# Second early chunk in the attention mix: widening the running-max head start and re-ordering TensorE work between the scores and the mixing loop

A Trainium2 kernel in raw Bass, reviewed for correctness before it was run.

## The reference

~~~python
import numpy as np
import jax
import jax.numpy as jnp
def _softmax(x, axis=-1):
    return jax.nn.softmax(x, axis=axis)
def _gelu(x):
    return jax.nn.gelu(x, approximate=True)
def _silu(x):
    return jax.nn.silu(x)
def _sigmoid(x):
    return jax.nn.sigmoid(x)
def _layernorm(x, axis=-1, eps=1e-05):
    m = jnp.mean(x, axis=axis, keepdims=True)
    v = jnp.var(x, axis=axis, keepdims=True)
    return (x - m) / jnp.sqrt(v + eps)
def _scatter_add(tgt, idx, src, axis=0):
    return tgt.at[idx].add(src)
def _segment_sum(src, seg, n):
    return jax.ops.segment_sum(src, seg, n)
kernel_name = 'mk_perceiver_d1_seqx_r4_d71b80'
def setup_inputs(seed: int=0):
    np.random.seed(seed)
    _w = jnp.asarray
    def _rec_inputs():
        import jax
        import jax.numpy as jnp
        _rk = jax.random.key(seed)
        x = 7.22e-05 + 1 * jax.random.normal(jax.random.fold_in(_rk, 1), (1, 128, 256), jnp.float32)
        _lenS = 128 - jax.random.randint(jax.random.fold_in(_rk, 7), (1,), 0, max(1, 128 // 4) + 1, jnp.int32)
        _lenS2 = 12544 - jax.random.randint(jax.random.fold_in(_rk, 8), (1,), 0, max(1, 12544 // 4) + 1, jnp.int32)
        _ctx_1024P = jax.random.normal(jax.random.fold_in(_rk, 11), (1, 16, 256), jnp.float32)
        _ctx_1024c = jax.random.dirichlet(jax.random.fold_in(_rk, 511), 0.3 * jnp.ones((16,), jnp.float32), (1, 12544))
        _ctx_1024t = jnp.einsum('bsk,bkd->bsd', _ctx_1024c, _ctx_1024P)
        _ctx_1024t = _ctx_1024t * jax.lax.rsqrt(jnp.mean(jnp.square(_ctx_1024t)) + 1e-12) * 0.953939
        ctx_1024 = -0.000514642 + 1.00011 * (_ctx_1024t + 0.3 * jax.random.normal(jax.random.fold_in(_rk, 611), (1, 12544, 256), jnp.float32))
        return (x, ctx_1024)
    x, ctx_1024 = _rec_inputs()
    def _L0_xattn_setup():
        import jax, jax.numpy as jnp
        import numpy as np
        B, L_ENC, L_DEC, D = (16, 128, 128, 256)
        key = jax.random.key(seed)
        k1, k2, k3, k4, k5, k6 = jax.random.split(key, 6)
        encoder_hc = jax.random.normal(k1, (B, L_ENC, D), dtype=jnp.float32)
        decoder_hq = jax.random.normal(k2, (B, L_DEC, D), dtype=jnp.float32)
        w_sim = jax.random.normal(k3, (3 * D,), dtype=jnp.float32) * 0.02
        b_sim = jax.random.normal(k4, (1,), dtype=jnp.float32) * 0.02
        W_qv = jax.random.normal(k5, (4 * D, D), dtype=jnp.float32) * 0.02
        b_qv = jax.random.normal(k6, (D,), dtype=jnp.float32) * 0.02
        return {'encoder_hc': encoder_hc, 'decoder_hq': decoder_hq, 'w_sim': w_sim, 'b_sim': b_sim, 'W_qv': W_qv, 'b_qv': b_qv}
    _L0_xattn_all = _L0_xattn_setup()
    _L0_xattn_in = {k: v for k, v in _L0_xattn_all.items() if k in ('w_sim', 'b_sim', 'W_qv', 'b_qv')}
    del _L0_xattn_all
    def _L0_attn_setup():
        import math
        import jax, jax.numpy as jnp
        import numpy as np
        N_HEAD = 16
        def _rope_cos_sin(l, head_dim):
            scale = jnp.arange(0, head_dim, 2, dtype=jnp.float32)[:head_dim // 2]
            freqs = 1.0 / 10000.0 ** scale
            angles = jnp.arange(l, dtype=jnp.float32)[:, None] * freqs[None, :]
            return (jnp.cos(angles), jnp.sin(angles))
        def _rope_apply(x, cos, sin):
            b, l, h, hd = x.shape
            xp = x.astype(jnp.float32).reshape(b, l, h, hd // 2, 2)
            xr, xi = (xp[..., 0], xp[..., 1])
            c = cos[None, :, None, :]
            s = sin[None, :, None, :]
            out_r = xr * c - xi * s
            out_i = xr * s + xi * c
            out = jnp.stack([out_r, out_i], axis=-1).reshape(b, l, h, hd)
            return out.astype(x.dtype)
        key = jax.random.key(seed)
        ks = jax.random.split(key, 9)
        b, l, d = (2, 512, 256)
        sc = 1.0 / math.sqrt(d)
        inp = {'x': jax.random.normal(ks[0], (b, l, d), dtype=jnp.float32), 'Wq': jax.random.normal(ks[1], (d, d), dtype=jnp.float32) * sc, 'bq': jnp.zeros((d,), dtype=jnp.float32), 'Wk': jax.random.normal(ks[2], (d, d), dtype=jnp.float32) * sc, 'bk': jnp.zeros((d,), dtype=jnp.float32), 'Wv': jax.random.normal(ks[3], (d, d), dtype=jnp.float32) * sc, 'bv': jnp.zeros((d,), dtype=jnp.float32), 'Wo': jax.random.normal(ks[4], (d, d), dtype=jnp.float32) * sc, 'bo': jnp.zeros((d,), dtype=jnp.float32)}
        return inp
    _L0_attn_all = _L0_attn_setup()
    _L0_attn_in = {k: v for k, v in _L0_attn_all.items() if k in ('Wq', 'bq', 'Wk', 'bk', 'Wv', 'bv', 'Wo', 'bo')}
    del _L0_attn_all
    def _L0_ffn_setup():
        import jax, jax.numpy as jnp
        import numpy as np
        DIM = 256
        def _reference_tuple_inner(x, W_r, W_k, W_v, mu_r, mu_k):
            B, T, C = x.shape
            x_prev = jnp.concatenate([jnp.zeros((B, 1, C), x.dtype), x[:, :-1, :]], axis=1)
            xr = mu_r * x + (1.0 - mu_r) * x_prev
            xk = mu_k * x + (1.0 - mu_k) * x_prev
            r = jax.nn.sigmoid(jnp.einsum('btc,dc->btd', xr, W_r))
            k = jnp.einsum('btc,dc->btd', xk, W_k)
            k_act = jnp.square(jax.nn.relu(k))
            out = r * jnp.einsum('btc,dc->btd', k_act, W_v)
            new_state = x[:, -1, :]
            return (out, new_state)
        key = jax.random.key(seed)
        ks = jax.random.split(key, 6)
        B, T, C = (8, 512, DIM)
        x = jax.random.normal(ks[0], (B, T, C), dtype=jnp.float32)
        s = 1.0 / np.sqrt(C)
        W_r = jax.random.uniform(ks[1], (C, C), jnp.float32, -s, s)
        W_k = jax.random.uniform(ks[2], (C, C), jnp.float32, -s, s)
        W_v = jax.random.uniform(ks[3], (C, C), jnp.float32, -s, s)
        mu_r = jax.random.uniform(ks[4], (C,), jnp.float32)
        mu_k = jax.random.uniform(ks[5], (C,), jnp.float32)
        return {'x': x, 'W_r': W_r, 'W_k': W_k, 'W_v': W_v, 'mu_r': mu_r, 'mu_k': mu_k}
    _L0_ffn_all = _L0_ffn_setup()
    _L0_ffn_in = {k: v for k, v in _L0_ffn_all.items() if k in ('W_r', 'W_k', 'W_v', 'mu_r', 'mu_k')}
    del _L0_ffn_all
    return {'x': x, 'ctx_1024': ctx_1024, 'L0_xattn_w_sim': _L0_xattn_in['w_sim'], 'L0_xattn_b_sim': _L0_xattn_in['b_sim'], 'L0_xattn_W_qv': _L0_xattn_in['W_qv'], 'L0_xattn_b_qv': _L0_xattn_in['b_qv'], 'L0_attn_Wq': _L0_attn_in['Wq'], 'L0_attn_bq': _L0_attn_in['bq'], 'L0_attn_Wk': _L0_attn_in['Wk'], 'L0_attn_bk': _L0_attn_in['bk'], 'L0_attn_Wv': _L0_attn_in['Wv'], 'L0_attn_bv': _L0_attn_in['bv'], 'L0_attn_Wo': _L0_attn_in['Wo'], 'L0_attn_bo': _L0_attn_in['bo'], 'L0_ffn_W_r': _L0_ffn_in['W_r'], 'L0_ffn_W_k': _L0_ffn_in['W_k'], 'L0_ffn_W_v': _L0_ffn_in['W_v'], 'L0_ffn_mu_r': _L0_ffn_in['mu_r'], 'L0_ffn_mu_k': _L0_ffn_in['mu_k']}
def reference(x, ctx_1024, L0_xattn_w_sim, L0_xattn_b_sim, L0_xattn_W_qv, L0_xattn_b_qv, L0_attn_Wq, L0_attn_bq, L0_attn_Wk, L0_attn_bk, L0_attn_Wv, L0_attn_bv, L0_attn_Wo, L0_attn_bo, L0_ffn_W_r, L0_ffn_W_k, L0_ffn_W_v, L0_ffn_mu_r, L0_ffn_mu_k):
    import jax
    import jax.numpy as jnp
    def _L0_xattn_ref(encoder_hc, decoder_hq, w_sim, b_sim, W_qv, b_qv):
        import jax, jax.numpy as jnp
        import numpy as np
        B, L_ENC, L_DEC, D = (16, 128, 128, 256)
        d = encoder_hc.shape[-1]
        w1, w2, w3 = (w_sim[:d], w_sim[d:2 * d], w_sim[2 * d:])
        Sim = (encoder_hc @ w1)[:, :, None] + (decoder_hq @ w2)[:, None, :] + jnp.einsum('bid,bjd->bij', encoder_hc * w3, decoder_hq) + b_sim[0]
        A = jax.nn.softmax(Sim, axis=2)
        hq_hat = jnp.einsum('bij,bjd->bid', A, decoder_hq)
        Batt = jax.nn.softmax(jnp.max(Sim, axis=2), axis=1)
        hc_bar = jnp.einsum('bi,bid->bd', Batt, encoder_hc)[:, None, :]
        hc_hat = jnp.broadcast_to(hc_bar, encoder_hc.shape)
        feats = jnp.concatenate([encoder_hc, hq_hat, encoder_hc * hq_hat, encoder_hc * hc_hat], axis=-1)
        hcq = feats @ W_qv + b_qv
        return hcq
    def _L0_attn_ref(x, Wq, bq, Wk, bk, Wv, bv, Wo, bo):
        import math
        import jax, jax.numpy as jnp
        import numpy as np
        N_HEAD = 16
        def _rope_cos_sin(l, head_dim):
            scale = jnp.arange(0, head_dim, 2, dtype=jnp.float32)[:head_dim // 2]
            freqs = 1.0 / 10000.0 ** scale
            angles = jnp.arange(l, dtype=jnp.float32)[:, None] * freqs[None, :]
            return (jnp.cos(angles), jnp.sin(angles))
        def _rope_apply(x, cos, sin):
            b, l, h, hd = x.shape
            xp = x.astype(jnp.float32).reshape(b, l, h, hd // 2, 2)
            xr, xi = (xp[..., 0], xp[..., 1])
            c = cos[None, :, None, :]
            s = sin[None, :, None, :]
            out_r = xr * c - xi * s
            out_i = xr * s + xi * c
            out = jnp.stack([out_r, out_i], axis=-1).reshape(b, l, h, hd)
            return out.astype(x.dtype)
        b, l, d = x.shape
        h = N_HEAD
        hd = d // h
        q = (x @ Wq + bq).reshape(b, l, h, hd)
        k = (x @ Wk + bk).reshape(b, l, h, hd)
        v = (x @ Wv + bv).reshape(b, l, h, hd)
        cos, sin = _rope_cos_sin(l, hd)
        q = _rope_apply(q, cos, sin)
        k = _rope_apply(k, cos, sin)
        score = jnp.einsum('blhd,bmhd->bhlm', q, k) / math.sqrt(hd)
        ctx = jnp.einsum('bhlm,bmhd->blhd', score, v).reshape(b, l, d)
        return ctx @ Wo + bo
    def _L0_ffn_ref(x, W_r, W_k, W_v, mu_r, mu_k):
        import jax, jax.numpy as jnp
        import numpy as np
        DIM = 256
        def _reference_tuple_inner(x, W_r, W_k, W_v, mu_r, mu_k):
            B, T, C = x.shape
            x_prev = jnp.concatenate([jnp.zeros((B, 1, C), x.dtype), x[:, :-1, :]], axis=1)
            xr = mu_r * x + (1.0 - mu_r) * x_prev
            xk = mu_k * x + (1.0 - mu_k) * x_prev
            r = jax.nn.sigmoid(jnp.einsum('btc,dc->btd', xr, W_r))
            k = jnp.einsum('btc,dc->btd', xk, W_k)
            k_act = jnp.square(jax.nn.relu(k))
            out = r * jnp.einsum('btc,dc->btd', k_act, W_v)
            new_state = x[:, -1, :]
            return (out, new_state)
        return _reference_tuple_inner(x, W_r, W_k, W_v, mu_r, mu_k)[0]
    x = x + _L0_xattn_ref(_layernorm(x, axis=-1), ctx_1024, L0_xattn_w_sim, L0_xattn_b_sim, L0_xattn_W_qv, L0_xattn_b_qv)
    x = x + _L0_attn_ref(_layernorm(x, axis=-1), L0_attn_Wq, L0_attn_bq, L0_attn_Wk, L0_attn_bk, L0_attn_Wv, L0_attn_bv, L0_attn_Wo, L0_attn_bo)
    x = x + _L0_ffn_ref(_layernorm(x, axis=-1), L0_ffn_W_r, L0_ffn_W_k, L0_ffn_W_v, L0_ffn_mu_r, L0_ffn_mu_k)
    return x
_drawn_inputs = setup_inputs
def setup_inputs(seed=0):
    import zlib
    import numpy as np
    out = dict(_drawn_inputs(seed))
    spreads = {'L0_attn_bq': (0.0, 0.1),
     'L0_attn_bk': (0.0, 0.1),
     'L0_attn_bv': (0.0, 0.1),
     'L0_attn_bo': (0.0, 2.0)}
    factors = {'L0_ffn_W_r': 8.0,
     'L0_ffn_W_k': 8.0,
     'L0_ffn_W_v': 8.0,
     'L0_ffn_mu_r': 8.0,
     'L0_ffn_mu_k': 8.0}
    for name, (base, spread) in spreads.items():
        noise = np.random.default_rng([zlib.crc32(name.encode()), seed]).standard_normal(out[name].shape)
        drawn = base * np.exp(spread * noise) if base else spread * noise
        out[name] = jnp.asarray(drawn.astype(out[name].dtype))
    for name, factor in factors.items():
        out[name] = (out[name] * factor).astype(out[name].dtype)
    return out
~~~

## The kernel before

This version passed the check below.

Parts that the change does not touch are left out, as marked.

~~~python
from contextlib import ExitStack
import numpy as np
import concourse.bass as bass
from concourse import mybir
P = 128
F32 = mybir.dt.float32
F32R = mybir.dt.float32r
BF16 = mybir.dt.bfloat16
ALU = mybir.AluOpType
ACT = mybir.ActivationFunctionType
AX_X = mybir.AxisListType.X
L = 128
D = 256
DH = D // P
HEADS = 16
HEAD_D = D // HEADS
S = 12544
TILES = 4
CHUNK = TILES * P
FULL = S // CHUNK
LAST_TILES = (S - FULL * CHUNK) // P
CHUNKS = FULL + 1
ITEM = CHUNK * DH
PAIRS = FULL // 2
RING = 10
PAIR_BUFS = 4
TURNED_BUFS = 4
LATE = CHUNKS - 2
EARLY = 1
EPS = 1e-5
WARM_START, WARM_NORM_1, WARM_COPY, WARM_NORM_2, WARM_SHIFT = 9, 2, 2, 8, 4
WARM_Q, WARM_HEADS = 2, 2
FAR_BELOW = 3.0e38
WB_QV = 0
WB_Q = 4 * DH
WB_K = WB_Q + DH
WB_V = WB_K + DH
WB_O = WB_V + DH
WB_FK = WB_O + DH
WB_FR = WB_FK + DH
WB_FV = WB_FR + DH
WB = WB_FV + DH
VC_W1, VC_W2, VC_W3, VC_MUR, VC_MUK = (DH * n for n in range(5))
BR_QV, BR_O, BR_Q, BR_K, BR_V, BR_SIM = (D * n for n in range(6))
BR = 5 * D + 1
C_MASK, C_COS, C_SIN, C_ALL = 0, P, P + D, P + 2 * D
def build(nc, x, keys_in, keys_last_in, rows_in, rows_last_in, weights_in, vec_in, bias_in, const_in, out):
    keys_full = keys_in.rearrange("(k p) n -> k p n", p=P)
    rows_full = rows_in.rearrange("(k p) n -> k p n", p=P)
    def tiles_of(k):
        return LAST_TILES if k == CHUNKS - 1 else TILES
    def width_of(k):
        return tiles_of(k) * P
    def is_native(k):
        return k % 4 == 0
    native_before = [sum(is_native(j) for j in range(k)) for k in range(CHUNKS + 1)]
    split_before = [k - native_before[k] for k in range(CHUNKS + 1)]
    KEY_SPLITS = split_before[CHUNKS]
    def row_use(k):
        return KEY_SPLITS + k - EARLY
    evictions = [(k, k + 1) for k in range(0, CHUNKS - 3, 2)] + [(k,) for k in range(CHUNKS - 3, CHUNKS)]
    EVICTIONS = len(evictions)
    eviction_of = {k: e for e, chunks in enumerate(evictions) for k in chunks}
    RUNNING = eviction_of[19] + 1
    exp_columns = [(k * CHUNK, (k + 1) * CHUNK) for k in range(6)] \
        + [(k * CHUNK, min((k + 2) * CHUNK, S)) for k in range(6, CHUNKS, 2)]
    EXPS = len(exp_columns)
    def exp_of(k):
        return k if k < 6 else 6 + (k - 6) // 2
    with ExitStack() as stack:
        def sb(name, shape, dt=F32):
            return stack.enter_context(nc.sbuf_tensor(name, shape, dt))
        def ps(name, shape, dt=F32):
            return stack.enter_context(nc.psum_tensor(name, shape, dt))
        def sem(name):
            return stack.enter_context(nc.semaphore(name))
        const = sb("const", [P, C_ALL])
        block_mask = const[:, C_MASK:C_MASK + P]
        rope_cos = const[:, C_COS:C_COS + D]
        rope_sin = const[:, C_SIN:C_SIN + D]
        ident = sb("ident", [P, P])
        ones = sb("ones", [P, P])
        idle = sb("idle", [P, CHUNK], BF16)
        w = sb("w", [P, WB, D])
        vec = sb("vec", [P, 5 * DH])
        bias = sb("bias", [1, BR])
        x_sb = sb("x_sb", [P, D])
        raw = sb("raw", [P, RING, ITEM])
        pair = sb("pair", [P, PAIR_BUFS, 2, ITEM], F32R)
        neg_scores = sb("neg_scores", [P, S])
        turned_high = sb("turned_high", [P, TURNED_BUFS, CHUNK], F32R)
        turned_early = sb("turned_early", [P, EARLY, CHUNK])
        turned_low = sb("turned_low", [P, TURNED_BUFS, CHUNK], F32R)
        neg_max = sb("neg_max", [P, EVICTIONS + 1])
        row_sum = sb("row_sum", [P, EXPS])
        early_sum = sb("early_sum", [P, EARLY])
        early_factor = sb("early_factor", [P, 1])
        early_mixed = sb("early_mixed", [P, D])
        early_part = sb("early_part", [P, D])
        low_part = sb("low_part", [P, D])
        acc = sb("acc", [P, D])
        total = sb("total", [P, 1])
        ln_six = sb("ln_six", [P, 3, 6])
        ln_mv = sb("ln_mv", [P, 3, 2])
        ln_var = sb("ln_var", [P, 3])
        ln_rstd = sb("ln_rstd", [P, 3])
        minus_half = sb("minus_half", [P, 1])
        normed = sb("normed", [P, 3, D])
        normed_t = sb("normed_t", [P, 2, DH, P])
        q_t = sb("q_t", [P, DH, P])
        q_high = sb("q_high", [P, DH, P], F32R)
        q_low = sb("q_low", [P, DH, P], F32R)
        warm = sb("warm", [P, 1])
        sigmoid_warm = sb("sigmoid_warm", [P, 1])
        sim_max = sb("sim_max", [P, 1])
        batt_neg_max = sb("batt_neg_max", [P, 1])
        batt = sb("batt", [P, 1])
        batt_inv = sb("batt_inv", [P, 1])
        hc_bar = sb("hc_bar", [P, DH])
        hc_hat_t = sb("hc_hat_t", [P, DH, P])
        total_inv = sb("total_inv", [P, 1])
        hq = sb("hq", [P, D])
        hq_t = sb("hq_t", [P, DH, P])
        h_hq_t = sb("h_hq_t", [P, DH, P])
        x1 = sb("x1", [P, D])
        with_cos = neg_scores[:, 0:2 * D].rearrange("p (a n) -> p a n", a=2)
        with_sin = neg_scores[:, 2 * D:4 * D].rearrange("p (a n) -> p a n", a=2)
        rotated = sb("rotated", [P, 2, D])
        v = sb("v", [P, D])
        q_rot_t = sb("q_rot_t", [P, DH, P])
        kv = sb("kv", [P, DH, P])
        heads_t = sb("heads_t", [P, DH, P])
        x2 = sb("x2", [P, D])
        shifted = sb("shifted", [P, DH, P + 1])
        step_t = sb("step_t", [P, DH, P])
        xk_t = sb("xk_t", [P, DH, P])
        xr_t = sb("xr_t", [P, DH, P])
        k_relu = sb("k_relu", [P, DH, P])
        k_act = sb("k_act", [P, DH, P])
        gate = sb("gate", [P, D])
        mixed_out = sb("mixed_out", [P, D])
        x3 = sb("x3", [P, D])
        scores_ps = ps("scores_ps", [P, 3, 2 * CHUNK])
        mixed_ps = ps("mixed_ps", [P, CHUNK])
        side_ps = ps("side_ps", [P, CHUNK])
        banks = [scores_ps[:, g, h * CHUNK:(h + 1) * CHUNK] for g in range(3) for h in range(2)]
        probs_turned_ps = (banks[1], banks[2], banks[3], banks[0])
        late_ps = banks[4][:, 0:D]
        early_ps = banks[4][:, D:2 * D]
        batt_ps = banks[5]
        hw1_ps = mixed_ps[:, 0:1]
        hcq_ps = side_ps[:, 0:D]
        turn_ps = banks[0][:, 0:D].rearrange("p (a l) -> p a l", a=DH)
        tail_idle_ps = banks[1]
        q_ps = banks[2][:, 0:D]
        k_ps = banks[3][:, 0:D]
        v_ps = mixed_ps[:, 0:D]
        kv_ps = banks[4][:, 0:D].rearrange("p (a l) -> p a l", a=DH)
        heads_ps = side_ps[:, 0:D].rearrange("p (a l) -> p a l", a=DH)
        x2_ps = banks[5][:, 0:D]
        r_ps = banks[3][:, 0:D]
        k_t_ps = (banks[2][:, 0:P], banks[4][:, 0:P])
        mix_ps = (mixed_ps[:, 0:P], side_ps[:, 0:P])
        x_loaded = sem("x_loaded")
        const_loaded = sem("const_loaded")
        vec_loaded = sem("vec_loaded")
        bias_loaded = sem("bias_loaded")
        w_qv_loaded = sem("w_qv_loaded")
        w_loaded = sem("w_loaded")
        ident_zeroed = sem("ident_zeroed")
        ident_done = sem("ident_done")
        idle_zeroed = sem("idle_zeroed")
        ones_set = sem("ones_set")
        loaded = [sem(f"loaded{r}") for r in range(RING)]
        out_stored = sem("out_stored")
        minus_half_set = sem("minus_half_set")
        shift_zeroed = sem("shift_zeroed")
        shifted_done = sem("shifted_done")
        stats_done = sem("stats_done")
        mv_done = sem("mv_done")
        var_done = sem("var_done")
        rstd_done = sem("rstd_done")
        normed_done = sem("normed_done")
        normed_turned = sem("normed_turned")
        normed_t_done = sem("normed_t_done")
        q_done = sem("q_done")
        q_high_done = sem("q_high_done")
        q_low_done = sem("q_low_done")
        high_done = sem("high_done")
        pool_high_done = sem("pool_high_done")
        low_done = sem("low_done")
        pair_used = sem("pair_used")
        native_done = sem("native_done")
        max_done = sem("max_done")
        exp_done = sem("exp_done")
        probs_turned_done = sem("probs_turned_done")
        probs_high_done = sem("probs_high_done")
        probs_low_done = sem("probs_low_done")
        early_turned = sem("early_turned")
        early_mixed_ps_done = sem("early_mixed_ps_done")
        early_factor_done = sem("early_factor_done")
        early_sum_scaled = sem("early_sum_scaled")
        early_mixed_done = sem("early_mixed_done")
        early_part_done = sem("early_part_done")
        low_part_done = sem("low_part_done")
        acc_done = sem("acc_done")
        total_done = sem("total_done")
        hw1_done = sem("hw1_done")
        sim_max_done = sem("sim_max_done")
        sim_max_spread = sem("sim_max_spread")
        batt_max_done = sem("batt_max_done")
        batt_done = sem("batt_done")
        hc_bar_done = sem("hc_bar_done")
        batt_inv_done = sem("batt_inv_done")
        hc_bar_scaled = sem("hc_bar_scaled")
        hc_hat_done = sem("hc_hat_done")
        total_inv_done = sem("total_inv_done")
        hq_done = sem("hq_done")
        hq_turned = sem("hq_turned")
        hq_t_done = sem("hq_t_done")
        h_hq_done = sem("h_hq_done")
        hcq_done = sem("hcq_done")
        x1_done = sem("x1_done")
        q_projected = sem("q_projected")
# ... lines 225 to 259 left out
        def _(sp):
# ... lines 261 to 278 left out
            for k in range(CHUNKS):
# ... lines 280 to 283 left out
                if k == 3:
                    sp.dma_start(w[:, 0:WB_Q, :], blocks_in[:, 0:WB_Q, :]).then_inc(w_qv_loaded, 16)
                if k == 12:
                    sp.dma_start(w[:, WB_Q:WB, :], blocks_in[:, WB_Q:WB, :]).then_inc(w_loaded, 16)
# ... lines 288 to 314 left out
        def _(act):
# ... lines 316 to 353 left out
            nc.scalar.activation(q_high[:, :, :], q_t[:, :, :], ACT.Copy).then_inc(q_high_done, 1)
            nc.scalar.activation(normed_t[:, 0, :, :], side_ps[:, 0:D].rearrange("p (a l) -> p a l", a=DH),
                                 ACT.Copy).then_inc(normed_t_done, 1)
            for k in range(2, CHUNKS):
# ... lines 358 to 371 left out
            for k in range(EARLY + 1, CHUNKS):
# ... lines 373 to 389 left out
                if k == EARLY + 9:
                    act.wait_ge(hc_bar_scaled, 1)
                    for a in range(DH):
                        nc.scalar.activation(hc_hat_t[:, a, :], normed_t[:, 0, a, :], ACT.Identity,
                                             scale=hc_bar[:, a:a + 1]).then_inc(hc_hat_done, 1)
                if k + 2 < CHUNKS:
# ... lines 396 to 405 left out
            act.wait_ge(normed_turned, 2)
            nc.scalar.activation(normed_t[:, 1, :, :], turn_ps, ACT.Copy).then_inc(normed_t_done, 1)
            act.wait_ge(v_projected, 1)
            nc.scalar.activation(v[:, :], v_ps, ACT.Copy).then_inc(v_done, 1)
# ... lines 410 to 425 left out
        def _(dve):
# ... lines 427 to 490 left out
            rows_low(EARLY)
            rows_low(EARLY + 1)
            probs_low(EARLY)
            rows_low(EARLY + 2)
            for k in range(EARLY + 1, CHUNKS):
                if k == EARLY + 3:
                    dve.wait_ge(sim_max_spread, 1)
                    nc.vector.tensor_reduce(batt_neg_max[:, :], batt_ps[:, 0:P], axis=AX_X, op=ALU.max,
                                            negate=True).then_inc(batt_max_done, 1)
                if k == EARLY + 8:
                    dve.wait_ge(hc_bar_done, 1)
                    nc.vector.reciprocal(batt_inv[:, :], batt_ps[:, DH:DH + 1]).then_inc(batt_inv_done, 1)
                    dve.wait_ge(batt_inv_done, 1)
                    nc.vector.tensor_scalar(hc_bar[:, :], batt_ps[:, 0:DH], batt_inv[:, :], None, ALU.mult)\
                        .then_inc(hc_bar_scaled, 1)
                if k == CHUNKS - 2:
                    dve.wait_ge(exp_done, EXPS)
                    dve.wait_ge(early_sum_scaled, 1)
                    nc.vector.tensor_reduce(total[:, :], row_sum[:, :], axis=AX_X, op=ALU.add).then_inc(total_done, 1)
                    dve.wait_ge(total_done, 1)
                    nc.vector.reciprocal(total_inv[:, :], total[:, :]).then_inc(total_inv_done, 1)
                probs_low(k)
                if k + 2 < CHUNKS:
                    rows_low(k + 2)
            dve.wait_ge(total_inv_done, 1)
            dve.wait_ge(early_part_done, 1)
            dve.wait_ge(pair_used, row_use(LATE))
            nc.vector.scalar_tensor_tensor(low_part[:, :], mixed_ps[:, D:2 * D], total_inv[:, :], early_part[:, :],
                                           ALU.mult, ALU.add).then_inc(low_part_done, 1)
            dve.wait_ge(low_part_done, 1)
            nc.vector.scalar_tensor_tensor(acc[:, :], mixed_ps[:, 0:D], total_inv[:, :], low_part[:, :],
                                           ALU.mult, ALU.add).then_inc(acc_done, 1)
            dve.wait_ge(acc_done, 1)
            dve.wait_ge(pair_used, row_use(CHUNKS))
            nc.vector.scalar_tensor_tensor(hq[:, :], late_ps, total_inv[:, :], acc[:, :],
                                           ALU.mult, ALU.add).then_inc(hq_done, 1)
            dve.wait_ge(hq_t_done, 1)
            nc.vector.tensor_tensor(out=h_hq_t[:, :, :], in0=normed_t[:, 0, :, :], in1=hq_t[:, :, :],
                                    op=ALU.mult).then_inc(h_hq_done, 1)
            dve.wait_ge(hcq_done, 1)
            layer_norm(1, hcq_ps)
            dve.wait_ge(const_loaded, 16)
            for done, (n, part_ps, projected) in enumerate(((1, k_ps, k_rows_projected), (0, q_ps, q_projected))):
                dve.wait_ge(projected, 1)
                nc.vector.tensor_tensor(out=with_cos[:, n, :], in0=part_ps, in1=rope_cos, op=ALU.mult)\
                    .then_inc(cos_done, 1)
                nc.vector.tensor_tensor(out=with_sin[:, n, :].rearrange("p (m c) -> p m c", c=2),
                                        in0=part_ps.rearrange("p (m c) -> p m c", c=2)[:, :, ::-1],
                                        in1=rope_sin.rearrange("p (m c) -> p m c", c=2), op=ALU.mult)\
                    .then_inc(sin_done, 1)
                dve.wait_ge(cos_done, done + 1)
                dve.wait_ge(sin_done, done + 1)
                nc.vector.tensor_tensor(out=rotated[:, n, :], in0=with_cos[:, n, :], in1=with_sin[:, n, :],
                                        op=ALU.add).then_inc(rotated_done, 1)
            dve.wait_ge(kv_done, 1)
            nc.vector.tensor_tensor(out=kv[:, :, :], in0=kv_ps, in1=block_mask.unsqueeze(1).to_broadcast([P, DH, P]),
                                    op=ALU.mult).then_inc(kv_masked, 1)
            dve.wait_ge(attn_done, 1)
            layer_norm(2, x2_ps)
            for a in range(DH):
                dve.wait_ge(shifted_done, a + 1)
                nc.vector.tensor_tensor(out=step_t[:, a, :], in0=shifted[:, a, 1:P + 1], in1=shifted[:, a, 0:P],
                                        op=ALU.subtract).then_inc(step_done, 1)
            for mixed_t, col, done in ((xk_t, VC_MUK, xk_done), (xr_t, VC_MUR, xr_done)):
                for a in range(DH):
                    dve.wait_ge(step_done, a + 1)
                    nc.vector.scalar_tensor_tensor(mixed_t[:, a, :], step_t[:, a, :], vec[:, col + a:col + a + 1],
                                                   shifted[:, a, 0:P], ALU.mult, ALU.add).then_inc(done, 1)
            for b in range(DH):
                dve.wait_ge(k_relu_done, b + 1)
                nc.vector.tensor_tensor(out=k_act[:, b, :], in0=k_relu[:, b, :], in1=k_relu[:, b, :], op=ALU.mult)\
                    .then_inc(k_act_done, 1)
            dve.wait_ge(gate_done, 1)
            for c in range(DH):
                dve.wait_ge(mix_done, c + 1)
                nc.vector.tensor_tensor(out=mixed_out[:, c * P:(c + 1) * P], in0=mix_ps[c],
                                        in1=gate[:, c * P:(c + 1) * P], op=ALU.mult).then_inc(mixed_out_done, 1)
            dve.wait_ge(x2_done, 1)
            for c in range(DH):
                dve.wait_ge(mixed_out_done, c + 1)
                nc.vector.tensor_tensor(out=x3[:, c * P:(c + 1) * P], in0=mixed_out[:, c * P:(c + 1) * P],
                                        in1=x2[:, c * P:(c + 1) * P], op=ALU.add).then_inc(x3_done, 1)
        @block.tensor
        def _(pe):
            def keep_warm(n, where):
                for _ in range(n):
                    nc.tensor.matmul(where, idle[:, 0:P], idle[:, :], start=True, stop=True)
            def turn_square(source):
                for a in range(DH):
                    last = nc.tensor.transpose(turn_ps[:, a, :], source[:, a * P:(a + 1) * P], ident[:, :])
                return last
            def add_bias(out_ps, col, start=True):
                nc.tensor.matmul(out_ps, ones[0:1, :], bias[0:1, col:col + D], start=start, stop=False)
            def scores(k):
                width = width_of(k)
                at = (k % 2) * CHUNK
                out_ps = scores_ps[:, k // 2 % 3, at:at + width]
                if k >= 6:
                    pe.wait_ge(max_done, eviction_of[k - 6] + 2)
                if is_native(k):
                    pe.wait_ge(loaded[slot(k)], loads(k))
                    for a in range(DH):
                        last = nc.tensor.matmul(out_ps, q_t[:, a, :], keys_part(raw[:, slot(k), :], k, a),
                                                start=(a == 0), stop=(a == DH - 1))
                    last.then_inc(native_done, 1)
                    return
                use = split_before[k]
                high, low = pair[:, use % PAIR_BUFS, 0, :], pair[:, use % PAIR_BUFS, 1, :]
                pe.wait_ge(high_done, use + 1)
                for a in range(DH):
                    nc.tensor.matmul(out_ps, q_high[:, a, :], keys_part(high, k, a), start=(a == 0), stop=False)
                for a in range(DH):
                    nc.tensor.matmul(out_ps, q_low[:, a, :], keys_part(high, k, a), start=False, stop=False)
                pe.wait_ge(low_done, use + 1)
                for a in range(DH):
                    last = nc.tensor.matmul(out_ps, q_high[:, a, :], keys_part(low, k, a), start=False,
                                            stop=(a == DH - 1))
                last.then_inc(pair_used, 1)
            def turn(k):
                pe.wait_ge(exp_done, exp_of(k) + 1)
                if k < EARLY:
                    pe.wait_ge(max_done, eviction_of[18 + k] + 2)
                elif TURNED_BUFS <= k < TURNED_BUFS + EARLY:
                    pe.wait_ge(early_turned, k - TURNED_BUFS + 1)
                elif k >= TURNED_BUFS + EARLY:
                    pe.wait_ge(probs_low_done, k - TURNED_BUFS - EARLY + 1)
                for t in range(tiles_of(k)):
                    col = k * CHUNK + t * P
                    last = nc.tensor.transpose(probs_turned_ps[k % TURNED_BUFS][:, t * P:(t + 1) * P],
                                               neg_scores[:, col:col + P], ident[:, :])
                last.then_inc(probs_turned_done, 1)
            def mix_early(k):
                if k == 0:
                    pe.wait_ge(max_done, eviction_of[22] + 2)
                pe.wait_ge(loaded[slot(CHUNKS + k)], loads(CHUNKS + k))
                pe.wait_ge(early_turned, k + 1)
                for t in range(TILES):
                    last = nc.tensor.matmul(early_ps, turned_early[:, k, t * P:(t + 1) * P],
                                            rows_tile(raw[:, slot(CHUNKS + k), :], t), start=(k == 0 and t == 0),
                                            stop=(k == EARLY - 1 and t == TILES - 1))
                last.then_inc(early_mixed_ps_done, 1)
            def mix(k):
                use = row_use(k)
                both = pair[:, use % PAIR_BUFS, :, :]
                high = pair[:, use % PAIR_BUFS, 0, :]
                low = pair[:, use % PAIR_BUFS, 1, :]
                pe.wait_ge(low_done, use + 1)
                pe.wait_ge(probs_low_done, k - EARLY + 1)
                for t in range(tiles_of(k)):
                    probs_high = turned_high[:, k % TURNED_BUFS, t * P:(t + 1) * P]
                    probs_low = turned_low[:, k % TURNED_BUFS, t * P:(t + 1) * P]
                    end = t == tiles_of(k) - 1
                    if k < LATE:
                        nc.tensor.matmul(mixed_ps[:, :].rearrange("p (h d) -> p h d", h=2), probs_high,
                                         both[:, :, t * D:(t + 1) * D], start=(k == EARLY and t == 0), stop=False)
                        last = nc.tensor.matmul(mixed_ps[:, 0:D], probs_low, rows_tile(high, t), start=False,
                                                stop=(k == LATE - 1 and end))
                    else:
                        nc.tensor.matmul(late_ps, probs_high, rows_tile(high, t), start=(k == LATE and t == 0),
                                         stop=False)
                        nc.tensor.matmul(late_ps, probs_high, rows_tile(low, t), start=False, stop=False)
                        last = nc.tensor.matmul(late_ps, probs_low, rows_tile(high, t), start=False,
                                                stop=(k == CHUNKS - 1 and end))
                last.then_inc(pair_used, 1)
            def features(kind, source, halves=range(DH), start=False, stop=False):
                for a in halves:
                    last = nc.tensor.matmul(hcq_ps, source[:, a, :], w[:, WB_QV + kind * DH + a, :],
                                            start=start and a == 0, stop=stop and a == DH - 1)
                return last
            pe.wait_ge(idle_zeroed, 1)
            keep_warm(WARM_START, mixed_ps[:, :])
            pe.wait_ge(ident_done, 1)
            pe.wait_ge(normed_done, 1)
            for a in range(DH):
                last = nc.tensor.transpose(side_ps[:, a * P:(a + 1) * P], normed[:, 0, a * P:(a + 1) * P], ident[:, :])
            last.then_inc(normed_turned, 1)
            pe.wait_ge(q_done, 1)
            for k in range(CHUNKS):
                if not is_native(k) and split_before[k] == 0:
                    pe.wait_ge(q_high_done, 1)
                    pe.wait_ge(q_low_done, 1)
                if k == CHUNKS - 1:
                    turn(0)
                scores(k)
                if k == 1:
                    pe.wait_ge(ones_set, 1)
                    pe.wait_ge(vec_loaded, 16)
                    pe.wait_ge(bias_loaded, 16)
                    pe.wait_ge(normed_t_done, 1)
                    for a in range(DH):
                        nc.tensor.matmul(hw1_ps, normed_t[:, 0, a, :], vec[:, VC_W1 + a:VC_W1 + a + 1],
                                         start=(a == 0), stop=False)
                    nc.tensor.matmul(hw1_ps, ones[0:1, :], bias[0:1, BR_SIM:BR_SIM + 1],
                                     start=False, stop=True).then_inc(hw1_done, 1)
                    add_bias(hcq_ps, BR_QV)
            mix_early(0)
            turn(1)
            pe.wait_ge(w_qv_loaded, 16)
            features(0, normed_t[:, 0, :, :])
            turn(2)
            pe.wait_ge(sim_max_done, 1)
            for k in range(EARLY, CHUNKS):
                if k + 2 < CHUNKS:
                    turn(k + 2)
                if k == EARLY + 1:
                    nc.tensor.matmul(batt_ps[:, 0:P], sim_max[:, 0:1].to_broadcast([P, P]), ident[:, :],
                                     start=True, stop=True).then_inc(sim_max_spread, 1)
                if k == EARLY + 6:
                    pe.wait_ge(batt_done, 1)
                    for a in range(DH):
                        nc.tensor.matmul(batt_ps[:, a:a + 1], normed[:, 0, a * P:(a + 1) * P], batt[:, :],
                                         start=True, stop=True)
                    nc.tensor.matmul(batt_ps[:, DH:DH + 1], ones[:, :], batt[:, :], start=True, stop=True)\
                        .then_inc(hc_bar_done, 1)
                if k == 10:
                    nc.tensor.matmul(hcq_ps, ident[:, :], x_sb[:, :], start=False, stop=False)
                mix(k)
            pe.wait_ge(hc_hat_done, DH)
            features(3, hc_hat_t, halves=[0])
            pe.wait_ge(hq_done, 1)
            turn_square(hq).then_inc(hq_turned, 1)
            features(3, hc_hat_t, halves=[1])
            pe.wait_ge(hq_t_done, 1)
            features(1, hq_t)
            pe.wait_ge(h_hq_done, 1)
            features(2, h_hq_t, stop=True).then_inc(hcq_done, 1)
            for out_ps, col in ((q_ps, BR_Q), (k_ps, BR_K), (v_ps, BR_V), (x2_ps, BR_O)):
                add_bias(out_ps, col)
            pe.wait_ge(w_loaded, 16)
            keep_warm(WARM_NORM_1, tail_idle_ps)
            pe.wait_ge(normed_done, 2)
            turn_square(normed[:, 1, :]).then_inc(normed_turned, 1)
            keep_warm(WARM_COPY, tail_idle_ps)
            pe.wait_ge(normed_t_done, 2)
            for out_ps, block_row, done in ((k_ps, WB_K, k_rows_projected), (q_ps, WB_Q, q_projected),
                                            (v_ps, WB_V, v_projected)):
                for a in range(DH):
                    last = nc.tensor.matmul(out_ps, normed_t[:, 1, a, :], w[:, block_row + a, :],
                                            start=False, stop=(a == DH - 1))
                last.then_inc(done, 1)
            pe.wait_ge(x1_done, 1)
            nc.tensor.matmul(x2_ps, ident[:, :], x1[:, :], start=False, stop=False)
            pe.wait_ge(rotated_done, 1)
            pe.wait_ge(v_done, 1)
            for a in range(DH):
                last = nc.tensor.matmul(kv_ps[:, a, :], rotated[:, 1, a * P:(a + 1) * P], v[:, a * P:(a + 1) * P],
                                        start=True, stop=True)
            last.then_inc(kv_done, 1)
            pe.wait_ge(rotated_done, 2)
            turn_square(rotated[:, 0, :]).then_inc(q_rot_turned, 1)
            keep_warm(WARM_Q, tail_idle_ps)
            pe.wait_ge(q_rot_t_done, 1)
            pe.wait_ge(kv_masked, 1)
            for a in range(DH):
                last = nc.tensor.matmul(heads_ps[:, a, :], kv[:, a, :], q_rot_t[:, a, :], start=True, stop=True)
            last.then_inc(heads_done, 1)
            keep_warm(WARM_HEADS, tail_idle_ps)
            pe.wait_ge(heads_copied, 1)
            for a in range(DH):
                last = nc.tensor.matmul(x2_ps, heads_t[:, a, :], w[:, WB_O + a, :], start=False, stop=(a == DH - 1))
            last.then_inc(attn_done, 1)
            keep_warm(WARM_NORM_2, tail_idle_ps)
            pe.wait_ge(normed_done, 3)
            turn_square(normed[:, 2, :]).then_inc(normed_turned, 1)
            keep_warm(WARM_SHIFT, tail_idle_ps)
            for a in range(DH):
                pe.wait_ge(xk_done, a + 1)
                for b in range(DH):
                    last = nc.tensor.matmul(k_t_ps[b], w[:, WB_FK + a, b * P:(b + 1) * P], xk_t[:, a, :],
                                            start=(a == 0), stop=(a == DH - 1))
                    if a == DH - 1:
                        last.then_inc(k_projected, 1)
            for a in range(DH):
                pe.wait_ge(xr_done, a + 1)
                last = nc.tensor.matmul(r_ps, xr_t[:, a, :], w[:, WB_FR + a, :], start=(a == 0), stop=(a == DH - 1))
            last.then_inc(r_projected, 1)
            for a in range(DH):
                pe.wait_ge(k_act_done, a + 1)
                for c in range(DH):
                    last = nc.tensor.matmul(mix_ps[c], k_act[:, a, :], w[:, WB_FV + a, c * P:(c + 1) * P],
                                            start=(a == 0), stop=(a == DH - 1))
                    if a == DH - 1:
                        last.then_inc(mix_done, 1)
def constants():
    c = np.zeros((P, C_ALL), np.float32)
    head = np.arange(P) // HEAD_D
    c[:, C_MASK:C_MASK + P] = (head[:, None] == head[None, :]) * np.float32(HEAD_D ** -0.5)
    power = np.arange(0, HEAD_D, 2).astype(np.float64)
    freqs = np.where(power < 10, 10000.0 ** -power, 0.0).astype(np.float32)
    angles = np.arange(L, dtype=np.float32)[:, None] * freqs[None, :]
    cos, sin = np.cos(angles), np.sin(angles)
    c[:, C_COS:C_COS + D] = np.tile(np.repeat(cos, 2, axis=1), (1, HEADS))
    c[:, C_SIN:C_SIN + D] = np.tile(np.stack([-sin, sin], axis=-1).reshape(L, HEAD_D), (1, HEADS))
    return c
def kernel(**inputs):
    import concourse.bacc as bacc
    from concourse.bass_utils import run_bass_kernel_spmd
    a = {name: np.asarray(value) for name, value in inputs.items()}
    def blocks(m):
        return [m[i:i + P] for i in range(0, m.shape[0], P)]
    packed = blocks(a["L0_xattn_W_qv"]) + blocks(a["L0_attn_Wq"]) + blocks(a["L0_attn_Wk"]) \
        + blocks(a["L0_attn_Wv"]) + blocks(a["L0_attn_Wo"]) + blocks(a["L0_ffn_W_k"].T) + blocks(a["L0_ffn_W_r"].T) + blocks(a["L0_ffn_W_v"].T)
    columns = [a["L0_xattn_w_sim"].reshape(3 * DH, P), a["L0_ffn_mu_r"].reshape(DH, P), a["L0_ffn_mu_k"].reshape(DH, P)]
    rows = [a["L0_xattn_b_qv"], a["L0_attn_bo"], a["L0_attn_bq"], a["L0_attn_bk"], a["L0_attn_bv"], a["L0_xattn_b_sim"]]
    ctx = a["ctx_1024"].reshape(S, D)
    at = FULL * CHUNK
    keys = ctx.T.reshape(DH, P, S)
    arrays = {
        "x": a["x"].reshape(L, D),
        "keys": keys[:, :, 0:at].reshape(DH, P, FULL, CHUNK).transpose(2, 1, 0, 3).reshape(FULL * P, ITEM),
        "keys_last": keys[:, :, at:S].transpose(1, 0, 2).reshape(P, DH * LAST_TILES * P),
        "rows": ctx[0:at].reshape(FULL, TILES, P, D).transpose(0, 2, 1, 3).reshape(FULL * P, ITEM),
        "rows_last": ctx[at:S].reshape(LAST_TILES, P, D).transpose(1, 0, 2).reshape(P, LAST_TILES * D),
        "weights": np.concatenate(packed, axis=1),
        "vec": np.concatenate(columns, axis=0).T,
        "bias": np.concatenate(rows).reshape(1, BR),
        "const": constants(),
    }
    arrays = {name + "_dram": np.ascontiguousarray(value) for name, value in arrays.items()}
    nc = bacc.Bacc("TRN2", target_bir_lowering=False, num_devices=1)
    args = [nc.dram_tensor(name, value.shape, F32, kind="ExternalInput").ap() for name, value in arrays.items()]
    out = nc.dram_tensor("out_dram", (L, D), F32, kind="ExternalOutput").ap()
    build(nc, *args, out)
    result = run_bass_kernel_spmd(nc, [arrays], core_ids=[0])
    return result.results[0]["out_dram"].reshape(1, L, D)
~~~

## The change

The change lets two chunks, not one, be exponentiated against a running maximum before the last scores are known. Their probabilities are transposed and mixed natively in fp32 and later rescaled by `early_factor`. TensorE now alternates `turn` and `mix_early`. The first `W_qv` feature matmuls move into the mixing loop, at `EARLY + 3` and `EARLY + 4`, where they fill TensorE gaps and no longer delay the start.

~~~diff
--- before.py
+++ after.py
@@ -25,9 +25,9 @@
 RING = 10
 PAIR_BUFS = 4
 TURNED_BUFS = 4
 LATE = CHUNKS - 2
-EARLY = 1
+EARLY = 2
 EPS = 1e-5
 WARM_START, WARM_NORM_1, WARM_COPY, WARM_NORM_2, WARM_SHIFT = 9, 2, 2, 8, 4
 WARM_Q, WARM_HEADS = 2, 2
 FAR_BELOW = 3.0e38
@@ -682,13 +682,13 @@
                                          start=(a == 0), stop=False)
                     nc.tensor.matmul(hw1_ps, ones[0:1, :], bias[0:1, BR_SIM:BR_SIM + 1],
                                      start=False, stop=True).then_inc(hw1_done, 1)
                     add_bias(hcq_ps, BR_QV)
+            turn(1)
             mix_early(0)
-            turn(1)
-            pe.wait_ge(w_qv_loaded, 16)
-            features(0, normed_t[:, 0, :, :])
             turn(2)
+            mix_early(1)
+            turn(3)
             pe.wait_ge(sim_max_done, 1)
             for k in range(EARLY, CHUNKS):
                 if k + 2 < CHUNKS:
                     turn(k + 2)
@@ -701,8 +701,13 @@
                         nc.tensor.matmul(batt_ps[:, a:a + 1], normed[:, 0, a * P:(a + 1) * P], batt[:, :],
                                          start=True, stop=True)
                     nc.tensor.matmul(batt_ps[:, DH:DH + 1], ones[:, :], batt[:, :], start=True, stop=True)\
                         .then_inc(hc_bar_done, 1)
+                if k == EARLY + 3:
+                    pe.wait_ge(w_qv_loaded, 16)
+                    features(0, normed_t[:, 0, :, :], halves=[0])
+                if k == EARLY + 4:
+                    features(0, normed_t[:, 0, :, :], halves=[1])
                 if k == 10:
                     nc.tensor.matmul(hcq_ps, ident[:, :], x_sb[:, :], start=False, stop=False)
                 mix(k)
             pe.wait_ge(hc_hat_done, DH)
~~~

## The check

The check is the build for the chip, then a run in the instruction-level simulator with its race detector on. The run must end, and the outputs must be finite and agree with the reference within bounds. The ways it can end:

A. it passes
B. a data race: two accesses to the same memory (SBUF, PSUM or DRAM) that nothing orders, a PSUM bank conflict among them
C. a semaphore race: a wait that different increments can meet, or an increment or clear that is not ordered with a wait and can change what the wait sees
D. deadlock or hang: instructions wait on each other for ever, whether the build finds the cycle, the simulator stops, or the run times out
E. NaN or inf turns up in an output or on the way
F. wrong values: finite, but they differ from the reference by more than the check allows
G. a read of memory that was never written or still holds another tile's data, or an access out of bounds
H. the build refuses the kernel: no space, an operand or instruction that the hardware rules do not allow, or a check of the builder such as low-precision accumulation
I. the chip stops the program with an error

## The review, before the run

Constants: `CHUNKS` = 25 and `LATE` = 23, with 18 key splits. Evictions 0 to 10 are the pairs (0,1) to (20,21); 11, 12 and 13 are chunks 22, 23 and 24. `scores(k)` waits for `eviction_of[k - 6] + 2`, so eviction e is finished at `max_done` >= e + 2.

**Least trusted: `turn(1)` and its PSUM bank.**
- `probs_turned_ps = (banks[1], banks[2], banks[3], banks[0])`, so `turn(1)` writes `banks[2]`. Chunk 20 has group 20//2%3 = 1 and half 0, so its scores are also in `banks[2]`. VectorE appears to read them in eviction 10, which is finished at `max_done` >= 12.
- With `EARLY = 2`, `turn(1)` takes the branch `pe.wait_ge(max_done, eviction_of[18 + k] + 2)`. That is `eviction_of[19] + 2` = 11, which covers only eviction 9. For k = 0 the same offset is harmless: bank 1 holds chunk 19, which shares eviction 9 with chunk 18.
- Before the change, `turn(1)` followed `mix_early(0)`, which waits for `eviction_of[22] + 2` = 13. Chunk 1's exp was also not early then, so it should have needed the final maximum. The change removes both protections.
- What remains is `exp_done` >= 2 and the wait in `scores(24)`, which is again 11. The early exp needs only the running maximum, and `RUNNING` = 10 suggests `max_done` >= 11.
- TensorE can therefore transpose into bank 2 while VectorE reads chunk 20. The Trainium skill's "PSUM — Partial Sum Buffer" page says TensorE and VectorE accesses to one bank and quadrant must be ordered.
- One thing could close this. If the omitted VectorE loop runs eviction 10 before the low part of chunk 23, `scores(23)`'s `low_done` wait orders it indirectly. Lows issued ahead of the eviction leave it open. No visible line settles this.

**Other banks.**
- `turn(0)`: bank 1, eviction 9, wait 11. Safe.
- `mix_early(0)`: bank 4, chunk 22, wait 13. Safe.
- `turn(2)`: bank 3, chunk 21, after `mix_early(0)`. Safe.
- `turn(3)`: bank 0, chunk 24; chunk 3's exp is not early, so it should follow the final maximum.
- `turn(4)` and `turn(5)` wait for `early_turned` 1 and 2; `turn(6)` waits for `probs_low_done` >= 1. These match the four-bank rotation.

**Accumulation groups.** `early_ps` starts at k = 0, t = 0 and stops at k = 1, t = 3, with nothing else in bank 4 between. `late_ps` starts much later. The moved `features(0, ...)` halves both use `start=False` in `side_ps`, after `add_bias(hcq_ps, BR_QV)` opened the group and before the final stop.

**Semaphore counts and progress.** `row_use(2)` = 18 follows the last key split, 17, and `row_use(CHUNKS)` = 41 matches 18 + 23 uses. Turns 0 to 3 precede the loop, which starts with `turn(4)`. The batt, `hc_bar` and `hc_hat` steps all shift with `EARLY`. No cycle is visible. Ring release and the early rescale are omitted, but the named buffers are sized by `EARLY`.

**Space.** `turned_early` grows by 2 KiB per partition. Adding up all SBUF tensors gives about 212.3 kB if each is rounded to 32 bytes. The limit is about 212,992 bytes, going by the roughly 208 KiB in the Trainium skill's "SBUF — State Buffer" page. It fits with under 1 kB to spare.

**Numerics.** Chunk 1 is inside the running maximum, so its exponentials stay at or below 1 and `early_factor` is at most 1. Native fp32 mixing loses no accuracy. `early_sum` has one column per early chunk.

Chances: A 31%, B 51%, C 2%, D 3%, E 1%, F 3%, G 1%, H 7%, I 1%.

Forecast: B

## The result

The version failed with a data race.

~~~text
PsumBankConflict: PSUM bank conflict (core 0): PE WRITE(scores_ps) and the earlier DVE READ(scores_ps) both use PSUM bank 2, partitions 0-31, and nothing orders them: the earlier instruction is DVE instruction #39 and engine PE is only synchronized with DVE instructions through #38. Two engines may not access one 2048-byte PSUM bank within the same 32-partition quadrant at the same time, reads included and whether or not their bytes overlap (here partitions 0-127 on DVE and 0-127 on PE): the bank is one single-ported RAM per partition and the hardware does not arbitrate. On trn2 the NEFF runs to completion and NRT reports TRAINIUM_NC_ERROR_TYPE_PSUM_COLLISION (NRT_EXEC_COMPLETED_WITH_ERR, code 1004), a colliding read can return corrupted data and a colliding Activation or DVE write is mostly dropped; measured for every pairing of a PE write, an Activation read or write and a DVE read or write in one block, clean across quadrants and across banks. Order the two with a semaphore wait, or put them on different banks. (neuron-cc's scheduler fences such pairs, in a pass concourse does not run; Tile serializes the accesses to each PSUM bank.)
Prior Instruction I-572 : DVE TensorScalarPtr wait:S[max_done]>=11 out=[dt.float32@neg_scores_set+10240:[[12544, 128], [1, 1024]], dt.float32@neg_max_set+11:[[15, 128], [1, 1]]] in=[dt.float32@scores_ps_set+1024:[[3072, 128], [1, 1024]], -1, dt.float32@neg_max_set+10:[[15, 128], [1, 1]]] op0=AluOpType.mult reverse0=False op1=AluOpType.min reverse1=False apply_transpose=False is_tensor_scalar_addr=False is_scalar_tensor_tensor=False is_tensor_tensor_scan=False negate_second_output=False  update:S[max_done]++1
Current Instruction I-997 :  PE Matmult wait:S[max_done]>=11 out=[dt.float32@scores_ps_set+1024:[[3072, 128], [1, 128]]] in=[dt.float32@ident_set:[[128, 128], [1, 128]], dt.float32@neg_scores_set+512:[[12544, 128], [1, 128]]] start_tensor_calc=True stop_tensor_calc=True is_transpose=True tile_size=(128, 128) tile_position=(0, 0) 
~~~

## The repair

A later version passed the same check. Against the failing version:

~~~diff
--- before.py
+++ after.py
@@ -603,19 +603,19 @@
                     nc.tensor.matmul(out_ps, q_low[:, a, :], keys_part(high, k, a), start=False, stop=False)
                 pe.wait_ge(low_done, use + 1)
                 for a in range(DH):
                     last = nc.tensor.matmul(out_ps, q_high[:, a, :], keys_part(low, k, a), start=False,
                                             stop=(a == DH - 1))
                 last.then_inc(pair_used, 1)
             def turn(k):
                 pe.wait_ge(exp_done, exp_of(k) + 1)
                 if k < EARLY:
-                    pe.wait_ge(max_done, eviction_of[18 + k] + 2)
+                    pe.wait_ge(max_done, eviction_of[19 + k] + 2)
                 elif TURNED_BUFS <= k < TURNED_BUFS + EARLY:
                     pe.wait_ge(early_turned, k - TURNED_BUFS + 1)
                 elif k >= TURNED_BUFS + EARLY:
                     pe.wait_ge(probs_low_done, k - TURNED_BUFS - EARLY + 1)
                 for t in range(tiles_of(k)):
                     col = k * CHUNK + t * P
                     last = nc.tensor.transpose(probs_turned_ps[k % TURNED_BUFS][:, t * P:(t + 1) * P],
                                                neg_scores[:, col:col + P], ident[:, :])
                 last.then_inc(probs_turned_done, 1)
~~~

## Why

The fault is the wait at the head of `turn(1)`, which is one eviction too early for the bank it writes.

`banks` lists the six score banks in order, and `probs_turned_ps = (banks[1], banks[2], banks[3], banks[0])` sends `turn(1)` to `banks[2]`. The last scores in that bank are those of chunk 20, since `scores_ps[:, k // 2 % 3, ...]` gives group 1, half 0. Chunks 20 and 21 form eviction 10. The code's own convention is that eviction e is finished at `max_done` >= e + 2, so bank 2 is free at 12.

With `EARLY = 2`, `turn(1)` enters `if k < EARLY:` and waits for `eviction_of[18 + k] + 2`. That is `eviction_of[19] + 2` = 9 + 2 = 11, the end of eviction 9. For k = 0 the index 18 is also one chunk low, because bank 1 holds chunk 19. Chunks 18 and 19 share eviction 9, so the result is still right.

The message matches on both sides.
- The DVE instruction I-572 reads `scores_ps_set+1024` over 1024 columns, which is banks 2 and 3. It writes `neg_scores_set+10240`, and 10240 / 512 = 20, so it is eviction 10. It writes `neg_max` column 11, waits for `max_done` >= 11 and then adds one.
- The PE instruction I-997 reads `neg_scores_set+512`, the first tile of chunk 1, and writes bank 2. It too waits for `max_done` >= 11.

Both are released by the same value, so this wait does not order them. The report says PE is synchronised with DVE only through #38 and the read is #39. So no earlier wait, such as the `low_done` wait in `scores(23)`, covered it. `exp_done` did not either.

Two edits of the change meet here. Before it, `turn(1)` stood after `mix_early(0)`, which waits for `eviction_of[22] + 2` = 13, so program order on TensorE covered bank 2. The change moved `turn(1)` in front of `mix_early(0)`, and `EARLY = 2` handed it to the branch whose index had been exercised only at k = 0. By the same reasoning, `EARLY = 2` with `turn(1)` left after `mix_early(0)` would keep this pair ordered (not run).

The repair changes one expression to `eviction_of[19 + k] + 2`. For k = 0 this is still 9 + 2 = 11. For k = 1 it is `eviction_of[20] + 2` = 12, a value that I-572's own increment brings. The transpose then starts after the read has completed, so this cures the race and does not merely quiet the checker. It adds no cycle: all the scores that eviction 10 needs are issued on TensorE before `turn(1)`, and the repaired version ran to its end. The repair is the whole difference to a version that passed.

The rest of the change has no part in the fault: the move of `features(0, ...)` into the loop, `mix_early(1)`, and `turn(2)` and `turn(3)`, which follow the wait for 13. The passing run keeps all of them.

The evidence does not show which instruction #38 is, nor how the omitted VectorE loop interleaves its key splits with its evictions.

## On a chip

Yes, it can do harm wherever the two accesses overlap in time. The Trainium skill's "PSUM — Partial Sum Buffer" page says that a TensorE write and a VectorE read in one bank and quadrant at the same time raise `PSUM_COLLISION` (status 1004) and that the colliding read mostly returns wrong data. By the code, the transpose also overwrites columns of chunk 20's scores, so a write that lands before the read would replace them; no chip run is shown.

## The review in hindsight

The review was right, and it named the pair that the tool reported: the `turn(1)` transpose against eviction 10's read of chunk 20 in bank 2.

The deciding step was to map the bank back to its last chunk and compare two numbers: "`eviction_of[19] + 2` = 11, which covers only eviction 9" against the 12 that eviction 10 needs. It also saw why the same offset is harmless at k = 0, and that the old order had been protected by `mix_early(0)`'s wait for 13.

The doubt it left open, that `scores(23)`'s `low_done` wait might order the pair indirectly, depended on VectorE lines that are left out. The report closes it: PE was not synchronised with the read. The review also read `RUNNING` = 10 as a sign that the early exponentials need only `max_done` >= 11, so that `exp_done` >= 2 would not order the pair either; the report agrees with that.

The places it called safe, namely the other banks, the accumulation groups and the space, are consistent with the repaired version, which passes with all of them unchanged.

## What to carry to other kernels

When a constant that counts special-case trips goes from 1 to 2, evaluate every index formula in that branch at the new trip; an offset that is one too low can be hidden at trip 0 because two items share one event. When a TensorE step is moved ahead of another, list the waits it used to inherit from the step before it and check that its own waits replace them. For a reused PSUM bank, go from the bank to its last earlier user, then to the semaphore value that this user's completion brings, and compare that with the wait.
